# A change to a kernel

A Trainium2 kernel in raw Bass. Each change is traced through the code before it is run; then its result is given, and at the end why.

## The inputs

From the reference program:

~~~python
kernel_name = 'mk_xattn_ffn_d1_seqx_r8_f1d4cc'
~~~

The reference program's inputs, by name, type and shape:

~~~text
x: float32 [16, 64, 512]
ctx_4096: float32 [16, 64, 512]
fside_Bx32xSxS2_0: float32 [16, 32, 64, 64]
mask_BxSxS2_bk0: bool [16, 64, 64]
L0_xattn_Wq: float32 [512, 4096]
L0_xattn_Wk: float32 [512, 4096]
L0_xattn_Wv: float32 [512, 4096]
L0_xattn_Wo: float32 [4096, 512]
L0_ffn_base_W: float32 [512, 512]
L0_ffn_base_b: float32 [512]
L0_ffn_router_W: float32 [15, 512]
L0_ffn_router_b: float32 [15]
L0_ffn_A: float32 [8, 16, 512]
L0_ffn_B: float32 [8, 512, 16]
L0_ffn_expert_map: int32 [15]
~~~

## The kernel

This version passes the check below. Parts that the changes do not touch are left out, as marked.

~~~python
from contextlib import ExitStack
import concourse.bass as bass
from concourse import mybir
F32 = mybir.dt.float32
F32R = mybir.dt.float32r
U32 = mybir.dt.uint32
U8 = mybir.dt.uint8
I32 = mybir.dt.int32
ALU = mybir.AluOpType
ACT = mybir.ActivationFunctionType
AX = mybir.AxisListType
P = 128
B, S, D, H, DH = 16, 64, 512, 32, 128
T = B * S
NT = T // P
DC = D // P
HALF = T // 2
NB = B // 2
NP = H // 2
E, R, NR = 8, 16, 15
ER = E * R
ARW = 256
SCALE = float(DH) ** -0.5
LORA_SCALE = 2.0
EPS = 1e-5
NEG = -1e30
SLOT = {1: 0, 2: 1, 6: 2, 7: 3, 5: 4, 3: 5, 4: 6}
PROD = {k: p for p, k in SLOT.items()}
TW = {2: 1, 3: 0, 4: 2, 6: 3}
RAW = {0: (0, 0), 1: (1, 0), 5: (1, 1)}
NV, NK, NQ = 16, 16, 16
NBLK = NV + NK + NQ
NSET = 4 + NK + NQ
Q0 = NV + NK - 1
QA = NV + NK
def is_q(n):
    return n == Q0 or n > QA
def block_of_q(m):
    return QA + m if m else Q0
def wset(n):
    return n // 4 if n < NV else n - 12
def last_of(w):
    return 4 * w + 3 if w < 4 else w + 12
def tokens_of(n):
    return n if n < 4 else (n + 1) % 4
ORDER = [(1, 1), (0, 2), (1, 2), (0, 4), (0, 3), (0, 7), (1, 6), (1, 7), (2, 1), (2, 2), (1, 5), (1, 3), (2, 6),
# ... lines 47 to 52 left out
DONE = {step: i + 1 for i, step in enumerate(ORDER)}
FIRST_TURN = [0, 1, 4, 6, 10, 12, 14, 16]
SECOND_TURN = [2, 3, 5, 7, 11, 13, 15, 17]
AGAIN = (8, 9)
NTURN = 18
SUM_ORDER = [1, 2, 3, 0, 4, 5, 6, 7]
NFW = DC + DC // 2 + 1
NX = 4
NRB = NT // 2
RB = 11
BASE = 16512
def xattn_ffn(nc, x, ctx_in, bias_in, mask_in, Wq, Wk, Wv, Wo, base_W, base_b, router_W, router_b,
# ... lines 65 to 77 left out
    v_hbm = nc.dram_tensor("v_hbm", (H // 4, NT, P, 4 * DH), F32).ap()
    k_hbm = nc.dram_tensor("k_hbm", (H, P, T), F32).ap()
    with ExitStack() as stack:
        def at(name, offset, shape, dt=F32):
            return nc.alloc_sbuf_tensor_at(name, shape, dt, offset=BASE + offset)
        def bank(name):
            return stack.enter_context(nc.psum_tensor(name, [P, 512], F32))
        def sem(name):
            return stack.enter_context(nc.semaphore(name))
# ... lines 87 to 121 left out
        ar = [at("ar_hi", R2, [P, DC, ARW], F32R), at("ar_lo", R2 + 4096, [P, DC, ARW], F32R)]
# ... lines 123 to 136 left out
        b12 = [at("b12_hi", R4 + 16384, [P, 2, HALF], F32R), at("b12_lo", R4 + 20480, [P, 2, HALF], F32R)]
# ... lines 138 to 177 left out
        pG = [pP[0], pP[1], pO[0], pO[1]]
# ... lines 179 to 183 left out
        def x_bank(n):
            return pP[0] if n > QA else (pP[0], pY[0])[n % 2]
        def y_bank(n):
            return pP[1] if n > QA else (pP[1], pY[1])[n % 2]
        def first_turn(j):
            return (pS, pO[0])[j % 2]
        def second_turn(j):
            return (pT_, pO[1])[j % 2]
# ... lines 192 to 210 left out
        b12_h, b12_l, a21_h, a21_l = sem("b12_h"), sem("b12_l"), sem("a21_h"), sem("a21_l")
# ... lines 212 to 228 left out
        def ffn_weight(n, part):
            src = pW[n]
            if n < DC // 2:
                c = 2 * n
                return (ar[part][:, c:c + 2, 0:ER + NR],
                        src[:, :].rearrange("p (c n) -> p c n", c=2)[:, :, 0:ER + NR])
            if n < NFW - 1:
                return fw[part][:, n - DC // 2, :], src[:, :]
            return bt[part][:, :], src[:, :]
        def of_parity(o, slot, i):
            return o[:, slot, :].rearrange("p (t i q) -> p t i q", i=2, q=S)[:, :, i, :]
        def raw_of(w):
            return (wv_raw, HALF) if w < 4 else (wk_raw[w % 2], DH)
        def raw_block(w, r, c):
            raw, width = raw_of(w)
            return raw[:, 2 * r:2 * r + 2, c * width:(c + 1) * width]
        def tw_of(w):
            return twv if w < 4 else twk
        def w_source(w, slot):
            return tw_of(w)[:, TW[slot], :, :] if slot in TW else raw_block(w, *RAW[slot])
        def w_part(w, part):
            return ((wv_hi, wv_lo) if w < 4 else (wk_hi, wk_lo))[part]
        def a_part(j, part):
            return ((co_hi, co_lo) if j < 4 else (xo_hi, xo_lo))[part]
        def tile_cols(j):
            return slice(j % 4 * P, (j % 4 + 1) * P)
        def piece(n, i):
            if is_q(n):
                return q[:, i % 2, i // 2 * HALF:(i // 2 + 1) * HALF]
            return stage[n % 2][i][:, :]
        def wait_piece(eng, n, i):
            if not is_q(n):
                if n >= 2:
                    eng.wait_ge(put[n % 2][i], 16 * (n // 2))
            elif n > QA:
                eng.wait_ge(s_full, 2 * (n - QA) - 1 + i % 2)
        def wait_raw(eng, w, *blocks):
            if w == 0:
                for r, c in blocks:
                    eng.wait_ge(ld_v0[r][c], 16)
            elif w < 4:
                eng.wait_ge(ld_wv, 16 * w)
            else:
                eng.wait_ge(ld_wk[w % 2], 16 * ((w - 4) // 2 + 1))
        def next_set(n):
            return wset(n + 1) if n + 1 < NBLK and wset(n + 1) != wset(n) else None
        def late_set(n):
            return wset(n) if n > 0 and wset(n - 1) != wset(n) else None
        def prep_at(n):
            if 18 <= n < 30 and n % 3 == 0:
                return 4 + (n - 18) // 3
            return None
        @block.sync
        def _(sp):
            def load_wv0(r, c):
                sp.dma_start(raw_block(0, r, c), wv_d[:, 2 * r:2 * r + 2, c * HALF:(c + 1) * HALF]
                             ).then_inc(ld_v0[r][c], 16)
            def load_ctx(t):
                sp.dma_start(ctx[:, t, :], ctx_d[:, t, :]).then_inc(ld_ctx[t], 16)
            def load_wv(w):
                sp.wait_ge(w_lo[5], w)
                sp.wait_ge(tw_made, 4 * w)
                sp.dma_start(wv_raw[:, :, :], wv_d[:, :, 2 * w * HALF:2 * (w + 1) * HALF]).then_inc(ld_wv, 16)
            def load_wk(w):
                if w >= 6:
                    sp.wait_ge(w_lo[5], w - 1)
                    sp.wait_ge(tw_made, 4 * (w - 1))
                n = w + 12
                src, m = (wq_d, max(n - QA, 0)) if is_q(n) else (wk_d, min(n - NV, NK - 1))
                sp.dma_start(wk_raw[w % 2][:, :, :], src[:, :, 2 * m * DH:2 * (m + 1) * DH]
                             ).then_inc(ld_wk[w % 2], 16)
            def load_bias(h):
                for f in range(2):
                    for i in range(2):
                        sp.dma_start(bias[h % 2][64 * f:64 * f + 64, i::2, :], bias_d[f, i, h]
                                     ).then_inc(ld_bias[h % 2], 16)
            def load_wo(i):
                sp.dma_start(wo_raw[:, :, :], wo_d[:, 2 * i:2 * i + 2, :]).then_inc(ld_wo, 16)
            def load_k(i):
                sp.dma_start(k[:, :, :], k_hbm[2 * i:2 * i + 2].rearrange("h p t -> p h t")).then_inc(ld_k, 16)
            def load_v(i):
                sp.dma_start(v[:, :, :], v_hbm[i // 2, :, :, i % 2 * 2 * DH:(i % 2 + 1) * 2 * DH]
                             .rearrange("t p n -> p t n")).then_inc(ld_v, 16)
            def store(n, i, made_):
                sp.wait_ge(made_, n + 1)
                if n < NV:
                    dst = v_hbm[n // 4 * 2 + i % 2, tokens_of(n) + 4 * (i // 2)]
                else:
                    dst = k_hbm[min(n - NV, NK - 1) * 2 + i % 2, :, i // 2 * HALF:(i // 2 + 1) * HALF]
                sp.dma_start(dst, stage[n % 2][i][:, :]).then_inc(put[n % 2][i], 16)
# ... lines 319 to 329 left out
            for n in range(QA):
                if n == Q0:
                    for i in range(4):
                        sp.wait_ge(put[1][i], 16 * (Q0 // 2))
                        sp.wait_ge(put[0][i], 16 * (NV // 2 + 1))
                    load_k(0)
                if 0 < n:
# ... lines 337 to 417 left out
            def rstd_of(n):
                pool.wait_ge(ve_made, n + 1)
                b = n % NX
                nc.gpsimd.tensor_tensor(rstd[:, b:b + 1], ve[:, b:b + 1], mhalf[:, :], ALU.pow).then_inc(rstd_made, 1)
# ... lines 422 to 441 left out
            def add_mask(h):
                pool.wait_ge(ld_bias[h % 2], 64 * (h // 2 + 1))
                b = bias[h % 2]
                nc.gpsimd.tensor_tensor(b[:, :, :], b[:, :, :], madd[:, :, :], ALU.add).then_inc(bias_made, 1)
# ... lines 446 to 473 left out
        def _(act):
            act.wait_ge(made0, 2)
            nc.scalar.activation(warm[:, :], mhalf[:, :], ACT.Exp).then_inc(warmed, 1)
            def copy_p1(n):
                act.wait_ge(prod, DONE[n, 1])
                if n >= 2:
                    act.wait_ge(c11_made, n)
                nc.scalar.copy(c1_s[:, :], x_bank(n)[:, :]).then_inc(c1_made, 1)
            def copy_u(n):
                act.wait_ge(prod, DONE[n, 6])
                if n >= 2:
                    act.wait_ge(c21_made, n - 1)
                nc.scalar.copy(u_s[n % 2][:, :], x_bank(n)[:, :]).then_inc(u_made, 1)
            def copy_v(n):
                act.wait_ge(prod, DONE[n, 5])
                if n >= 1:
                    act.wait_ge(c22_made, n)
                nc.scalar.copy(v_s[:, :], x_bank(n)[:, :]).then_inc(v_made, 1)
            def copy_c12(n):
                act.wait_ge(prod, DONE[n, 3])
                wait_piece(act, n, 1)
                nc.scalar.copy(piece(n, 1), x_bank(n)[:, :]).then_inc(c12_made, 1)
            def higher(w, slot):
                if w >= 1 and w != 4:
                    act.wait_ge(prod, DONE[last_of(w - 1), PROD[slot]])
                if slot in TW:
                    act.wait_ge(tw_made, 4 * w + 1 + TW[slot])
                else:
                    wait_raw(act, w, RAW[slot])
                nc.scalar.copy(w_part(w, 0)[:, slot, :, :], w_source(w, slot)).then_inc(w_hi[slot], 1)
            def first_high(j):
                act.wait_ge(turned, FIRST_TURN[j] + 1)
                nc.scalar.copy(a_part(j, 0)[:, 0:2, :, tile_cols(j)],
                               first_turn(j)[:, :].rearrange("p (k c t) -> p k c t", k=2, c=2)).then_inc(a01_hi, 1)
            def rows_out(j):
                act.wait_ge(turned, AGAIN[1] + 1 if j == 0 else SECOND_TURN[j] + 1)
                if j != 1:
                    act.wait_ge(sum_step, 4 * SUM_ORDER.index(j))
                nc.scalar.copy(low[j // 4][:, :, :], second_turn(j)[:, :].rearrange("p (c t) -> p c t", c=DC)
                               ).then_inc(low_made, 1)
            def last_high(j):
                cols = tile_cols(j)
                act.wait_ge(turned, SECOND_TURN[j] + 1)
                nc.scalar.copy(a_part(j, 0)[:, 6, :, cols],
                               second_turn(j)[:, 2 * P:4 * P].rearrange("p (c t) -> p c t", c=2)).then_inc(a6_hi, 1)
            def sums_high(j):
                act.wait_ge(sum_step, 4 * (SUM_ORDER.index(j) + 1))
                nc.scalar.copy(a_part(j, 0)[:, 2:6, :, tile_cols(j)], sums_a[j // 4][:, :, :, :]).then_inc(as_hi, 1)
            def piece_of_first(i, p, bank_, made_):
                act.wait_ge(prod, DONE[0, p])
                nc.scalar.copy(piece(0, i), bank_[:, :]).then_inc(made_, 1)
            first_high(0)
            higher(0, 0)
            first_high(1)
            higher(0, 1)
            last_high(0)
            act.wait_ge(turned, SECOND_TURN[0] + 1)
            nc.scalar.copy(a21[0][:, :, :], second_turn(0)[:, 0:2 * P].rearrange("p (c t) -> p c t", c=2)
                           ).then_inc(a21_h, 1)
            wait_raw(act, 0, (0, 1))
            nc.scalar.copy(b12[0][:, :, :], raw_block(0, 0, 1)).then_inc(b12_h, 1)
            rows_out(1)
            last_high(1)
            piece_of_first(0, 2, pP[0], c11_made)
            copy_p1(1)
            higher(0, 5)
            sums_high(1)
            piece_of_first(2, 4, pP[1], c21_made)
            higher(0, 3)
            piece_of_first(1, 3, pP[0], c12_made)
            higher(0, 2)
            piece_of_first(3, 7, pP[1], c22_made)
            first_high(2)
            copy_u(1)
            rows_out(2)
            last_high(2)
            higher(0, 4)
            copy_p1(2)
            sums_high(2)
            copy_v(1)
            higher(0, 6)
            copy_c12(1)
            copy_u(2)
            first_high(3)
            rows_out(3)
            last_high(3)
            copy_v(2)
            sums_high(3)
            for n in range(3, QA):
                w, late, j = next_set(n), late_set(n), prep_at(n)
                copy_p1(n)
                if w is not None:
# ... lines 566 to 588 left out
                if w is not None:
                    higher(w, 4)
            def exp(h):
                act.wait_ge(sub_made, h + 1)
                nc.scalar.activation(pr[h % 2][:, :, :], pr[h % 2][:, :, :], ACT.Exp).then_inc(exp_made, 1)
            def turned_p(h):
                act.wait_ge(t_full, h + 1)
                if h >= 2:
                    act.wait_ge(o_full, 2 * (h - 1))
                nc.scalar.copy(pT[h % 2][:, :, :], pT_of[h % 2][:, :].rearrange("p (j q) -> p j q", q=64)
                               ).then_inc(t_made, 1)
            def o_high(h):
                i, s = h // 2, h % 2
                for n in range(2):
                    act.wait_ge(o_full, 2 * h + n + 1)
                    if s == 0 and n == 0 and i >= 1:
                        act.wait_ge(y_full, NT * i)
                    nc.scalar.copy(of_parity(oT[0], s, n), pO_of[s][n][:, :].rearrange("p (t q) -> p t q", q=S)
                                   ).then_inc(o_hi, 1)
            def wo_high(i):
                act.wait_ge(ld_wo, 16 * (i + 1))
                if i >= 2:
                    act.wait_ge(y_full, NT * (i - 1))
                nc.scalar.copy(wo[i % 2][0][:, :, :], wo_raw[:, :, :]).then_inc(wo_h, 1)
            def split_ffn(n):
                act.wait_ge(fw_full, n + 1)
                dst, src = ffn_weight(n, 0)
                if n == NFW - 1:
                    nc.scalar.mul(dst, src, LORA_SCALE).then_inc(fw_hi, 1)
                else:
                    nc.scalar.copy(dst, src).then_inc(fw_hi, 1)
            n, w, late = QA, next_set(QA), late_set(QA)
            copy_p1(n)
            higher(w, 0)
            copy_c12(n - 1)
            higher(late, 5)
            higher(w, 1)
            higher(late, 6)
            copy_u(n)
            higher(w, 2)
            exp(0)
            higher(w, 3)
            copy_v(n)
            higher(w, 4)
            copy_c12(n)
            higher(w, 5)
            exp(1)
            higher(w, 6)
            n, w = QA + 1, next_set(QA + 1)
            copy_p1(n)
            higher(w, 0)
            higher(w, 1)
            copy_u(n)
            higher(w, 2)
            higher(w, 3)
            wo_high(0)
            copy_v(n)
            higher(w, 4)
            copy_c12(n)
            higher(w, 5)
            higher(w, 6)
            def higher_of(w, slot):
                if w is not None:
                    higher(w, slot)
            for i in range(NP - 2):
# ... lines 654 to 660 left out
                copy_p1(n)
                exp(h + 2)
                higher_of(w, 0)
                exp(h + 3)
                higher_of(w, 1)
                copy_u(n)
                higher_of(w, 2)
                higher_of(w, 3)
                copy_v(n)
                higher_of(w, 4)
                wo_high(i + 1)
# ... lines 672 to 674 left out
            h = 2 * (NP - 2)
            turned_p(h)
            turned_p(h + 1)
            o_high(h)
            o_high(h + 1)
            exp(h + 2)
            split_ffn(0)
            split_ffn(1)
            exp(h + 3)
            split_ffn(2)
            split_ffn(3)
            wo_high(NP - 1)
            turned_p(h + 2)
            turned_p(h + 3)
            split_ffn(4)
            split_ffn(5)
            o_high(h + 2)
            o_high(h + 3)
            split_ffn(6)
            for i in range(NT + 1):
                if i < NT:
                    b = i % NX
                    act.wait_ge(shift_made, i + 1)
                    if i >= NX:
                        act.wait_ge(turned, NTURN + i - NX + 1)
                    nc.scalar.activation(xn2[:, b, :], y[:, i, :], ACT.Identity, scale=rstd[:, b:b + 1],
                                         bias=shift[:, b:b + 1]).then_inc(xn2_made, 1)
                if i >= 1:
                    t = i - 1
                    act.wait_ge(turned, NTURN + t + 1)
                    nc.scalar.copy(xT_hi[:, :, t * P:(t + 1) * P],
                                   pTurn[t % 2][:, :].rearrange("p (c t) -> p c t", c=DC)).then_inc(turned_hi, 1)
            for n in range(NT // NRB):
# ... lines 708 to 710 left out
            for t in range(NT):
                act.wait_ge(hwT_full, t + 1)
                nc.scalar.copy(hwT_hi[:, t % 2, :], pTurn[t % 2][:, 0:P]).then_inc(hwT_h, 1)
        @block.vector
        def _(dve):
            def lower(dst, src, hi, done):
                nc.vector.tensor_tensor(dst, src, hi.bitcast(F32), ALU.subtract).then_inc(done, 1)
            def lower_w(w, slot):
                dve.wait_ge(w_hi[slot], w + 1)
                lower(w_part(w, 1)[:, slot, :, :], w_source(w, slot), w_part(w, 0)[:, slot, :, :], w_lo[slot])
            def make_c11(n):
                dve.wait_ge(prod, DONE[n, 2])
                dve.wait_ge(c1_made, n)
                wait_piece(dve, n, 0)
                nc.vector.tensor_tensor(piece(n, 0), y_bank(n)[:, :], c1_s[:, :], ALU.add).then_inc(c11_made, 1)
            def make_c22(n):
                dve.wait_ge(prod, DONE[n, 7])
                dve.wait_ge(v_made, n)
                wait_piece(dve, n, 3)
                nc.vector.tensor_tensor(piece(n, 3), y_bank(n)[:, :], v_s[:, :], ALU.add).then_inc(c22_made, 1)
            def make_c21(n):
                dve.wait_ge(prod, DONE[n, 4])
                wait_piece(dve, n, 2)
                nc.vector.tensor_tensor(piece(n, 2), y_bank(n)[:, :], u_s[n % 2][:, :], ALU.add).then_inc(c21_made, 1)
            def first_low(j):
                cols = tile_cols(j)
                dve.wait_ge(a01_hi, j + 1)
                lower(a_part(j, 1)[:, 0:2, :, cols], first_turn(j)[:, :].rearrange("p (k c t) -> p k c t", k=2, c=2),
                      a_part(j, 0)[:, 0:2, :, cols], a01_lo)
            def last_low(j):
                cols = tile_cols(j)
                dve.wait_ge(a6_hi, j + 1)
                lower(a_part(j, 1)[:, 6, :, cols], second_turn(j)[:, 2 * P:4 * P].rearrange("p (c t) -> p c t", c=2),
                      a_part(j, 0)[:, 6, :, cols], a6_lo)
            def sums_of_a(j):
                low_, s, k = low[j // 4], sums_a[j // 4], SUM_ORDER.index(j)
                one = first_turn(j)[:, :].rearrange("p (k c t) -> p k c t", k=2, c=2)
                dve.wait_ge(low_made, k + 1)
                if k >= 1:
                    dve.wait_ge(as_lo, k)
                nc.vector.tensor_tensor(s[:, 2, :, :], low_[:, 0:2, :], low_[:, 2:4, :], ALU.add).then_inc(sum_step, 1)
                if j >= 3:
                    first_low(j)
                dve.wait_ge(sum_step, 4 * k + 1)
                nc.vector.tensor_tensor(s[:, 0, :, :], s[:, 2, :, :], one[:, 0, :, :], ALU.subtract
                                        ).then_inc(sum_step, 1)
                nc.vector.tensor_tensor(s[:, 1, :, :], one[:, 0, :, :], low_[:, 0:2, :], ALU.subtract
                                        ).then_inc(sum_step, 1)
                dve.wait_ge(sum_step, 4 * k + 2)
                nc.vector.tensor_tensor(s[:, 3, :, :], one[:, 1, :, :], s[:, 0, :, :], ALU.subtract
                                        ).then_inc(sum_step, 1)
                if j >= 1:
                    last_low(j)
            def sums_low(j):
                cols = tile_cols(j)
                dve.wait_ge(as_hi, SUM_ORDER.index(j) + 1)
                lower(a_part(j, 1)[:, 2:6, :, cols], sums_a[j // 4][:, :, :, :], a_part(j, 0)[:, 2:6, :, cols], as_lo)
            def sums(n, t):
                nc.vector.bn_stats(st[:, n % NX, :], y[:, t, :]).then_inc(ln_step, 1)
            def aggregate(n):
                nc.vector.bn_aggr(mv[:, n % NX, :], st[:, n % NX, :]).then_inc(ln_step, 1)
            def plus_eps(n):
                b = n % NX
                nc.vector.tensor_scalar(ve[:, b:b + 1], mv[:, b, 1:2], EPS, None, ALU.add
                                        ).then_inc(ve_made, 1)
            def moments(n):
                dve.wait_ge(ln_step, 2 * n + 1)
                aggregate(n)
            def add_eps(n):
                dve.wait_ge(ln_step, 2 * n + 2)
                plus_eps(n)
            def moments_of_x(n):
                for m, t in ((2 * n, n), (2 * n + 1, n + 4)):
                    dve.wait_ge(ld_x[t], 16)
                    sums(m, t)
                for m in (2 * n, 2 * n + 1):
                    dve.wait_ge(ln_step, 4 * n + m - 2 * n + 1)
                    aggregate(m)
                for m in (2 * n, 2 * n + 1):
                    dve.wait_ge(ln_step, 4 * n + m - 2 * n + 3)
                    plus_eps(m)
            def normalise(n):
                for m, t in ((2 * n, n), (2 * n + 1, n + 4)):
                    b = m % NX
                    dve.wait_ge(rstd_made, m + 1)
                    if m >= NX:
                        dve.wait_ge(turned, 10 + m - NX + 1)
                    nc.vector.tensor_scalar(xn[:, b, :], y[:, t, :], mv[:, b, 0:1], rstd[:, b:b + 1],
                                            ALU.subtract, ALU.mult).then_inc(xn_made, 1)
            def first_t3():
                for rc in ((0, 1), (1, 1)):
                    dve.wait_ge(ld_v0[rc[0]][rc[1]], 16)
                nc.vector.tensor_tensor(twv[:, 0, :, :], raw_block(0, 1, 1), raw_block(0, 0, 1), ALU.subtract
                                        ).then_inc(tw_made, 1)
            def first_t2():
                dve.wait_ge(tw_made, 1)
                nc.vector.tensor_tensor(twv[:, 1, :, :], twv[:, 0, :, :], raw_block(0, 0, 0), ALU.add
                                        ).then_inc(tw_made, 1)
            def first_t1():
                nc.vector.tensor_tensor(twv[:, 2, :, :], raw_block(0, 0, 1), raw_block(0, 0, 0), ALU.subtract
                                        ).then_inc(tw_made, 1)
            def first_t4():
                dve.wait_ge(tw_made, 2)
                nc.vector.tensor_tensor(twv[:, 3, :, :], raw_block(0, 1, 0), twv[:, 1, :, :], ALU.subtract
                                        ).then_inc(tw_made, 1)
            lower_w(0, 0)
            first_low(0)
            first_low(1)
            lower_w(0, 1)
            dve.wait_ge(a21_h, 1)
            last_low(0)
            lower(a21[1][:, :, :], second_turn(0)[:, 0:2 * P].rearrange("p (c t) -> p c t", c=2), a21[0][:, :, :],
                  a21_l)
            dve.wait_ge(b12_h, 1)
            lower(b12[1][:, :, :], raw_block(0, 0, 1), b12[0][:, :, :], b12_l)
            sums_of_a(1)
            lower_w(0, 5)
            sums_low(1)
            first_t3()
            first_t2()
            lower_w(0, 3)
            lower_w(0, 2)
            make_c11(1)
            first_low(2)
            first_t1()
            first_t4()
            lower_w(0, 4)
            sums_of_a(2)
            make_c11(2)
            sums_low(2)
            lower_w(0, 6)
            make_c22(1)
            sums_of_a(3)
            make_c21(1)
            make_c22(2)
            sums_low(3)
            for n in range(3, QA):
                w, late, j = next_set(n), late_set(n), prep_at(n)
                if w is not None:
                    lower_w(w, 0)
                if late is not None:
                    lower_w(late, 5)
                make_c11(n)
                if w is not None:
                    lower_w(w, 1)
                make_c21(n - 1)
                if late is not None:
                    lower_w(late, 6)
                if j is not None:
                    sums_of_a(j)
                if w is not None:
                    lower_w(w, 2)
                    lower_w(w, 3)
                if j is not None:
                    sums_low(j)
                if n == 5:
                    sums_of_a(0)
                make_c22(n)
                if n == 5:
                    sums_low(0)
# ... lines 871 to 879 left out
                if 17 <= n < 29 and n % 3 == 2:
                    normalise((n - 17) // 3)
            def split_ffn(n):
                dve.wait_ge(fw_hi, n + 1)
                dst, src = ffn_weight(n, 1)
                hi, _ = ffn_weight(n, 0)
                if n == NFW - 1:
                    nc.vector.scalar_tensor_tensor(out=dst, in0=src, scalar=LORA_SCALE, in1=hi.bitcast(F32),
                                                   op0=ALU.mult, op1=ALU.subtract).then_inc(fw_lo, 1)
                else:
                    lower(dst, src, hi, fw_lo)
            last_pair = NP - 1
            def add_tile(pair, t):
                if pair < 0:
                    return
                dve.wait_ge(y_full, pair * NT + (t + 1))
                src = pL[t % 4] if pair == last_pair else pY[t % 2]
                nc.vector.tensor_tensor(y[:, t, :], y[:, t, :], src[:, :], ALU.add).then_inc(y_added, 1)
            def biased(h):
                dve.wait_ge(s_full, h + 1)
                dve.wait_ge(bias_made, h + 1)
                if h >= 2:
                    dve.wait_ge(t_full, h - 1)
                nc.vector.scalar_tensor_tensor(out=pr[h % 2][:, :, :],
                                               in0=pY[h % 2][:, :].rearrange("p (b k) -> p b k", k=S),
                                               scalar=SCALE, in1=bias[h % 2][:, :, :], op0=ALU.mult,
                                               op1=ALU.add).then_inc(s_read, 1)
            def largest(h):
                dve.wait_ge(s_read, h + 1)
                nc.vector.tensor_reduce(mx[h % 2][:, :], pr[h % 2][:, :, :], AX.X, ALU.max).then_inc(sm_step, 1)
            def less_max(h):
                dve.wait_ge(sm_step, 8 * (h // 2) + h % 2 + 1)
                nc.vector.tensor_tensor(pr[h % 2][:, :, :], pr[h % 2][:, :, :],
                                        mx[h % 2][:, :].unsqueeze(2).to_broadcast([P, NB, S]),
                                        ALU.subtract).then_inc(sub_made, 1)
            def add_up(h):
                c = 8 * (h // 2) + 3 * (h % 2) + 2
                dve.wait_ge(exp_made, h + 1)
                nc.vector.tensor_reduce(sm[h % 2][:, :], pr[h % 2][:, :, :], AX.X, ALU.add).then_inc(sm_step, 1)
                dve.wait_ge(sm_step, c + 1)
                nc.vector.reciprocal(rs[h % 2][:, :], sm[h % 2][:, :]).then_inc(sm_step, 1)
                dve.wait_ge(sm_step, c + 2)
                nc.vector.tensor_tensor(rs[h % 2][:, :], rs[h % 2][:, :], some[:, :], ALU.mult).then_inc(sm_step, 1)
            def weights(h):
                dve.wait_ge(sm_step, 8 * (h // 2) + 3 * (h % 2) + 5)
                nc.vector.tensor_tensor(pr[h % 2][:, :, :], pr[h % 2][:, :, :],
                                        rs[h % 2][:, :].unsqueeze(2).to_broadcast([P, NB, S]),
                                        ALU.mult).then_inc(p_made, 1)
            def o_low(h, n):
                s = h % 2
                dve.wait_ge(o_hi, 2 * h + n + 1)
                lower(of_parity(oT[1], s, n), pO_of[s][n][:, :].rearrange("p (t q) -> p t q", q=S),
                      of_parity(oT[0], s, n), o_lo)
            def lower_wo(i):
                dve.wait_ge(wo_h, i + 1)
                hi, lo = wo[i % 2]
                lower(lo[:, :, :], wo_raw[:, :, :], hi[:, :, :], wo_l)
            def lower_of(w, slot):
                if w is not None:
                    lower_w(w, slot)
            n, w, late = QA, next_set(QA), late_set(QA)
            lower_w(w, 0)
            lower_w(late, 5)
            make_c11(n)
            lower_w(w, 1)
            make_c21(n - 1)
            lower_w(late, 6)
            biased(0)
            lower_w(w, 2)
            largest(0)
            biased(1)
            less_max(0)
            largest(1)
            lower_w(w, 3)
            less_max(1)
            make_c22(n)
            lower_w(w, 4)
            add_up(0)
            lower_w(w, 5)
            make_c21(n)
            n, w2 = QA + 1, next_set(QA + 1)
            weights(0)
            lower_w(w, 6)
            lower_w(w2, 0)
            make_c11(n)
            add_up(1)
            lower_w(w2, 1)
            weights(1)
            lower_w(w2, 2)
            lower_w(w2, 3)
            make_c22(n)
            lower_w(w2, 4)
            lower_wo(0)
            lower_w(w2, 5)
            make_c21(n)
            lower_w(w2, 6)
            for i in range(NP - 2):
# ... lines 977 to 987 left out
                o_low(h + 1, 0)
                make_c11(n)
                o_low(h + 1, 1)
                lower_of(w, 0)
                add_up(h + 2)
                weights(h + 2)
                add_up(h + 3)
# ... lines 995 to 1028 left out
            biased(h + 3)
            split_ffn(0)
            largest(h + 3)
            add_tile(i, 0)
            split_ffn(1)
            less_max(h + 3)
            add_tile(i, 1)
            add_up(h + 2)
            add_tile(i, 2)
            weights(h + 2)
            add_tile(i, 3)
            add_up(h + 3)
            split_ffn(2)
            add_tile(i, 4)
            weights(h + 3)
            split_ffn(3)
            add_tile(i, 5)
            add_tile(i, 6)
            add_tile(i, 7)
            lower_wo(NP - 1)
            o_low(h + 2, 0)
            o_low(h + 2, 1)
            split_ffn(4)
            split_ffn(5)
            o_low(h + 3, 0)
            o_low(h + 3, 1)
            split_ffn(6)
            dve.wait_ge(sel_made, E)
            for part in range(2):
                ins = nc.vector.memset(ar[part][:, :, ER + NR:ARW].bitcast(U32), 0)
            ins.then_inc(sel_made, 1)
            def chain(ins, n):
                ins.then_inc(r_step, 1)
                dve.wait_ge(r_step, n + 1)
            def two(bank_):
                return bank_[:, :].rearrange("p (t n) -> p t n", t=2)
            def keep(k):
                n = k * RB
                tiles = slice(k * NRB, (k + 1) * NRB)
                dve.wait_ge(g_full, (k + 1) * NRB)
                for i in (2 * k, 2 * k + 1):
                    ins = nc.vector.tensor_tensor(lg[:, 2 * i:2 * i + 2, :], two(pG[i])[:, :, ER:ER + NR],
                                                  rb[:, :].unsqueeze(1).to_broadcast([P, 2, NR]), ALU.add)
                    chain(ins, n + i - 2 * k)
# ... lines 1073 to 1120 left out
            def lower_hw(t):
                dve.wait_ge(hwT_h, t + 1)
                lower(hwT_lo[:, t % 2, :], pTurn[t % 2][:, 0:P], hwT_hi[:, t % 2, :], hwT_l)
            def plus_bb(t):
                nc.vector.tensor_tensor(y[:, t, :], y[:, t, :], bb[:, :], ALU.add).then_inc(yb_made, 1)
# ... lines 1126 to 1142 left out
        def _(pe):
            def product(bank_, pairs, first=True, last=True, read_between=False):
                terms = [(a[i], b[j]) for a, b in pairs for i, j in ((0, 0), (1, 0), (0, 1))]
                for n, (a, b) in enumerate(terms):
                    mm = nc.tensor.matmul(bank_, a, b, start=first and n == 0, stop=last and n == len(terms) - 1,
                                          skip_group_check=read_between)
                return mm
            def of_slots(j, slot, w):
                cols, hi, lo = tile_cols(j), w_part(w, 0), w_part(w, 1)
                return [((co_hi[:, slot, c, cols], co_lo[:, slot, c, cols]), (hi[:, slot, c, :], lo[:, slot, c, :]))
                        for c in range(2)]
            def times(n, p):
                w, slot = wset(n), SLOT[p]
                pe.wait_ge(w_lo[slot], w + 1)
                if n < 4 or n in (7, Q0):
                    j = 7 if n == Q0 else n % 7
                    if 2 <= slot <= 5:
                        pe.wait_ge(as_lo, SUM_ORDER.index(j) + 1)
                    else:
                        pe.wait_ge(a6_lo if slot == 6 else a01_lo, j + 1)
                if p in (1, 2):
                    before = n - 1 if n > QA else n - 2
                    if n == 2:
                        pe.wait_ge(c12_made if p == 1 else c22_made, 1)
                    elif before >= 0:
                        pe.wait_ge(c12_made if p == 1 else c21_made, before + 1)
                else:
                    pe.wait_ge({6: c1_made, 7: c11_made, 5: u_made, 3: v_made, 4: c22_made}[p],
                               n + 1 if p in (7, 4) else n)
                hi, lo = w_part(w, 0), w_part(w, 1)
                if n < NV:
                    pairs = of_slots(tokens_of(n), slot, w)
                else:
                    ah, al = (xo_hi, xo_lo) if is_q(n) else (co_hi, co_lo)
                    pairs = [((hi[:, slot, c, :], lo[:, slot, c, :]), (ah[:, slot, c, :], al[:, slot, c, :]))
                             for c in range(2)]
                dst = (x_bank if p in (1, 6, 5, 3) else y_bank)(n)
                product(dst[:, :], pairs, first=p in (1, 2, 7), last=p in (2, 3, 4), read_between=True).then_inc(prod, 1)
            def turn(src, dst):
                for c in range(DC):
                    mm = nc.tensor.transpose(dst[:, c * P:(c + 1) * P], src[:, c * P:(c + 1) * P], ident[:, :])
                mm.then_inc(turned, 1)
            def turn_ctx(t, dst):
                pe.wait_ge(ld_ctx[t], 16)
                turn(ctx[:, t, :], dst)
            def turn_pair(j):
# ... lines 1189 to 1198 left out
                else:
# ... lines 1200 to 1202 left out
                    turn(xn[:, (m + 1) % NX, :], second_turn(j))
            def warm_up(count):
                for _ in range(count):
                    nc.tensor.transpose(pY[1][:, 0:P], ident[:, :], ident[:, :])
            pe.wait_ge(made, 1)
            cols0 = tile_cols(0)
            a21_b12 = [((a21[0][:, c, :], a21[1][:, c, :]), (b12[0][:, c, :], b12[1][:, c, :])) for c in range(2)]
            a11_b12 = [((co_hi[:, 0, c, cols0], co_lo[:, 0, c, cols0]), (b12[0][:, c, :], b12[1][:, c, :]))
                       for c in range(2)]
            a21_b11 = [((a21[0][:, c, :], a21[1][:, c, :]), (wv_hi[:, 0, c, :], wv_lo[:, 0, c, :])) for c in range(2)]
            a22_b21 = [((co_hi[:, 6, c, cols0], co_lo[:, 6, c, cols0]), (wv_hi[:, 1, c, :], wv_lo[:, 1, c, :]))
                       for c in range(2)]
            a12_b22 = [((co_hi[:, 1, c, cols0], co_lo[:, 1, c, cols0]), (wv_hi[:, 5, c, :], wv_lo[:, 5, c, :]))
                       for c in range(2)]
            a22_b22 = [((co_hi[:, 6, c, cols0], co_lo[:, 6, c, cols0]), (wv_hi[:, 5, c, :], wv_lo[:, 5, c, :]))
                       for c in range(2)]
            warm_up(8)
            turn_ctx(0, first_turn(0))
            warm_up(4)
            turn_ctx(1, first_turn(1))
            warm_up(8)
            pe.wait_ge(w_lo[0], 1)
            pe.wait_ge(a01_lo, 1)
            product(pP[0][:, :], of_slots(0, 0, 0), last=False)
            times(1, 1)
            turn_ctx(4, second_turn(0))
            pe.wait_ge(w_lo[1], 1)
            product(pP[0][:, :], of_slots(0, 1, 0), first=False).then_inc(prod, 1)
            times(1, 2)
            turn_ctx(5, second_turn(1))
            pe.wait_ge(a21_l, 1)
            product(pP[1][:, :], a21_b11, last=False)
            pe.wait_ge(a6_lo, 1)
            product(pP[1][:, :], a22_b21, first=False).then_inc(prod, 1)
            pe.wait_ge(c11_made, 1)
            pe.wait_ge(b12_l, 1)
            product(pP[0][:, :], a11_b12, last=False)
            pe.wait_ge(w_lo[5], 1)
            product(pP[0][:, :], a12_b22, first=False).then_inc(prod, 1)
            pe.wait_ge(c21_made, 1)
            product(pP[1][:, :], a21_b12, last=False)
            product(pP[1][:, :], a22_b22, first=False).then_inc(prod, 1)
            turn_pair(2)
            times(1, 6)
# ... lines 1247 to 1271 left out
            def scores(h):
                m, s = h // 2, h % 2
                n = block_of_q(m)
                if s == 0:
                    pe.wait_ge(ld_k, 16 * (m + 1))
                pe.wait_ge(c12_made if s else c11_made, n + 1)
                if m == 0:
                    pe.wait_ge(c21_made if s else c12_made, Q0 + 1)
                elif m == 1:
                    pe.wait_ge(s_read, s + 1)
                else:
                    pe.wait_ge(y_added, NT * (m - 1) - 1 + s)
                for blk in range(NB):
                    if blk == NB // 2:
                        pe.wait_ge(c22_made if s else c21_made, n + 1)
                    for half in range(2):
                        b = 4 * (blk // 2) + 2 * half + blk % 2
                        mm = nc.tensor.matmul(pY[s][64 * half:64 * half + 64, blk * S:(blk + 1) * S],
                                              q[:, s, b * S:(b + 1) * S], k[:, s, b * S:(b + 1) * S],
                                              start=True, stop=True)
                mm.then_inc(s_full, 1)
            def turn_p(h):
                pe.wait_ge(p_made, h + 1)
                if h >= 2:
                    pe.wait_ge(o_lo, 4 * (h // 2))
                for j in range(NB // 2):
                    mm = nc.tensor.transpose(pT_of[h % 2][:, j * P:(j + 1) * P],
                                             pr[h % 2][:, 2 * j:2 * j + 2, :].rearrange("p a k -> p (a k)"), ident[:, :])
                mm.then_inc(t_full, 1)
            def times_v(h):
                s = h % 2
                if s == 0:
                    pe.wait_ge(ld_v, 16 * (h // 2 + 1))
                    pe.wait_ge(t_made, h + 1)
                else:
                    pe.wait_ge(t_made, h + 1)
                for t in range(NT):
                    for d in range(2):
                        for i in range(2):
                            rows = slice(64 * i, 64 * i + 64)
                            mm = nc.tensor.matmul(pO_of[s][i][64 * d:64 * d + 64, t * S:(t + 1) * S],
                                                  v[rows, t, s * DH + 64 * d:s * DH + 64 * d + 64],
                                                  pT[s][rows, t, :], start=True, stop=True)
                            if t == NT - 1 and d == 1:
                                mm.then_inc(o_full, 1)
            def times_wo(pair, t, heads=(0, 1)):
                if pair < last_pair:
                    if t == 0:
                        pe.wait_ge(wo_l, pair + 1)
                        pe.wait_ge(o_lo, 4 * (pair + 1))
                    if t < 2:
                        pe.wait_ge(s_read, 2 * pair + 3 + t)
                    else:
                        pe.wait_ge(y_added, pair * NT + t - 1)
                dst = pL[t % 4] if pair == last_pair else pY[t % 2]
                cols = slice(t * P, (t + 1) * P)
                o, w = oT, wo[pair % 2]
                mm = product(dst[:, :], [((o[0][:, i, cols], o[1][:, i, cols]), (w[0][:, i, :], w[1][:, i, :]))
                                         for i in heads], first=heads[0] == 0, last=heads[-1] == 1)
                if heads[-1] == 1:
                    mm.then_inc(y_full, 1)
            def ffn_weights(n):
                dst = pW[n]
                if n == 0:
                    pe.wait_ge(ld_a, 32)
                    pe.wait_ge(c12_made, NBLK)
                    pe.wait_ge(c21_made, NBLK)
                elif n == DC // 2:
                    pe.wait_ge(ld_ffn, 16 * (1 + DC))
                if n >= 2:
                    pe.wait_ge(fw_lo, n - 1)
                if n < DC // 2:
                    for i in range(2):
                        c = 2 * n + i
                        nc.tensor.transpose(dst[:, i * ARW:i * ARW + ER], a_raw[:, c * P:(c + 1) * P],
                                            ident[:, :])
                        mm = nc.tensor.transpose(dst[:, i * ARW + ER:i * ARW + ER + NR],
                                                 r_raw[:, c * P:(c + 1) * P], ident[0:NR, 0:NR])
                elif n < NFW - 1:
                    d = n - DC // 2
                    for o in range(DC):
                        mm = nc.tensor.transpose(dst[:, o * P:(o + 1) * P], bw_raw[:, o, d * P:(d + 1) * P],
                                                 ident[:, :])
                else:
                    for o in range(DC):
                        mm = nc.tensor.transpose(dst[:, o * P:(o + 1) * P], b_raw[:, o, :], ident[:, :])
                mm.then_inc(fw_full, 1)
            n = QA
            times(n, 1)
            times(n - 1, 3)
            times(n, 2)
            times(n - 1, 4)
            times(n, 6)
            scores(0)
            scores(1)
            for p in (7, 5, 3, 4):
                times(n, p)
            for p in (1, 2, 6, 7, 5, 3, 4):
                times(n + 1, p)
            for i in range(NP - 2):
                n = QA + 2 + i
                h = 2 * i
                turn_p(h)
                turn_p(h + 1)
                scores(h + 2)
                scores(h + 3)
                times_v(h)
                times_v(h + 1)
                for p in (1, 2, 6, 7):
# ... lines 1381 to 1396 left out
            scores(h + 2)
            times_v(h)
            times_v(h + 1)
            scores(h + 3)
            ffn_weights(0)
            ffn_weights(1)
            for t in range(4):
                times_wo(i, t)
            ffn_weights(2)
            ffn_weights(3)
            for t in range(4, NT):
                times_wo(i, t)
            turn_p(h + 2)
            turn_p(h + 3)
            ffn_weights(4)
            ffn_weights(5)
            times_v(h + 2)
            times_v(h + 3)
            ffn_weights(6)
            def turn_last(t):
                pe.wait_ge(xn2_made, t + 1)
                if t >= 2:
                    pe.wait_ge(turned_lo, t - 1)
                turn(xn2[:, t % NX, :], pTurn[t % 2])
            def xt_parts(t):
                cols = slice(t * P, (t + 1) * P)
                return [(xT_hi[:, c, cols], xT_lo[:, c, cols]) for c in range(DC)]
            def h_and_logits(t):
                pe.wait_ge(turned_lo, t + 1)
                if t == 0:
                    pe.wait_ge(fw_lo, NFW)
                    pe.wait_ge(sel_made, E + 1)
                product(pG[t // 2][:, t % 2 * ARW:(t % 2 + 1) * ARW],
                        [(xt, (ar[0][:, c, :], ar[1][:, c, :])) for c, xt in enumerate(xt_parts(t))]
                        ).then_inc(g_full, 1)
            def base(t):
                if t >= 4:
                    pe.wait_ge(out_made, t - 3)
                elif t >= 2:
                    pe.wait_ge(hw_made, NRB)
                product(pF[t % 4][:, :], [(xt, (fw[0][:, c, :], fw[1][:, c, :])) for c, xt in enumerate(xt_parts(t))],
                        last=False)
            def turn_hw(t):
                pe.wait_ge(hw_made, t + 1)
                if t >= 2:
                    pe.wait_ge(hwT_l, t - 1)
                nc.tensor.transpose(pTurn[t % 2][:, 0:P], hw[:, t, :], ident[:, :]).then_inc(hwT_full, 1)
            def lora(t):
                pe.wait_ge(hwT_l, t + 1)
                product(pF[t % 4][:, :], [((hwT_hi[:, t % 2, :], hwT_lo[:, t % 2, :]), (bt[0][:, :], bt[1][:, :]))],
                        first=False).then_inc(f_full, 1)
            pe.wait_ge(wo_l, last_pair + 1)
# ... lines 1449 to 1481 left out
_INS = ["x", "ctx_4096", "fside_Bx32xSxS2_0", "mask_BxSxS2_bk0", "L0_xattn_Wq", "L0_xattn_Wk", "L0_xattn_Wv",
        "L0_xattn_Wo", "L0_ffn_base_W", "L0_ffn_base_b", "L0_ffn_router_W", "L0_ffn_router_b", "L0_ffn_A",
        "L0_ffn_B", "L0_ffn_expert_map"]
def kernel(**inputs):
# ... lines 1486 to 1491 left out
    for name in _INS:
        a = _np.ascontiguousarray(inputs[name])
        arrays[f"in_{name}"] = a
        args.append(nc.dram_tensor(f"in_{name}", a.shape, _mybir.dt.from_np(a.dtype), kind="ExternalInput").ap())
    out = nc.dram_tensor("out_0", (B, S, D), _mybir.dt.float32, kind="ExternalOutput").ap()
# ... lines 1497 to 1500 left out
~~~

## The check

Each version is built for the chip and then run in the instruction-level simulator with its race detector on. The run must end, and the outputs must be finite and agree with the reference within bounds. A version can fail by a data race, a semaphore race, a deadlock, NaN or inf, wrong values, a read of memory that it has not written, or a refusal by the build. The simulator fills memory that was never written with NaN and refuses most reads of bytes that still belong to an earlier tile.

## Change 1, to the kernel above

~~~diff
--- before.py
+++ after.py
@@ -20,6 +20,7 @@
 E, R, NR = 8, 16, 15
 ER = E * R
 ARW = 256
+GW = 144
 SCALE = float(DH) ** -0.5
 LORA_SCALE = 2.0
 EPS = 1e-5
@@ -526,22 +527,22 @@
             higher(0, 0)
             first_high(1)
             higher(0, 1)
+            wait_raw(act, 0, (0, 1))
+            nc.scalar.copy(b12[0][:, :, :], raw_block(0, 0, 1)).then_inc(b12_h, 1)
+            higher(0, 5)
             last_high(0)
             act.wait_ge(turned, SECOND_TURN[0] + 1)
             nc.scalar.copy(a21[0][:, :, :], second_turn(0)[:, 0:2 * P].rearrange("p (c t) -> p c t", c=2)
                            ).then_inc(a21_h, 1)
-            wait_raw(act, 0, (0, 1))
-            nc.scalar.copy(b12[0][:, :, :], raw_block(0, 0, 1)).then_inc(b12_h, 1)
             rows_out(1)
             last_high(1)
             piece_of_first(0, 2, pP[0], c11_made)
             copy_p1(1)
-            higher(0, 5)
+            higher(0, 3)
             sums_high(1)
             piece_of_first(2, 4, pP[1], c21_made)
-            higher(0, 3)
+            higher(0, 2)
             piece_of_first(1, 3, pP[0], c12_made)
-            higher(0, 2)
             piece_of_first(3, 7, pP[1], c22_made)
             first_high(2)
             copy_u(1)
@@ -549,8 +550,8 @@
             last_high(2)
             higher(0, 4)
             copy_p1(2)
+            copy_v(1)
             sums_high(2)
-            copy_v(1)
             higher(0, 6)
             copy_c12(1)
             copy_u(2)
@@ -626,10 +627,10 @@
             higher(late, 6)
             copy_u(n)
             higher(w, 2)
-            exp(0)
             higher(w, 3)
             copy_v(n)
             higher(w, 4)
+            exp(0)
             copy_c12(n)
             higher(w, 5)
             exp(1)
@@ -684,13 +685,13 @@
             split_ffn(2)
             split_ffn(3)
             wo_high(NP - 1)
+            split_ffn(4)
             turned_p(h + 2)
             turned_p(h + 3)
-            split_ffn(4)
             split_ffn(5)
+            split_ffn(6)
             o_high(h + 2)
             o_high(h + 3)
-            split_ffn(6)
             for i in range(NT + 1):
                 if i < NT:
                     b = i % NX
@@ -813,22 +814,22 @@
                 dve.wait_ge(tw_made, 2)
                 nc.vector.tensor_tensor(twv[:, 3, :, :], raw_block(0, 1, 0), twv[:, 1, :, :], ALU.subtract
                                         ).then_inc(tw_made, 1)
+            first_low(0)
             lower_w(0, 0)
-            first_low(0)
             first_low(1)
             lower_w(0, 1)
+            dve.wait_ge(b12_h, 1)
+            lower(b12[1][:, :, :], raw_block(0, 0, 1), b12[0][:, :, :], b12_l)
+            first_t3()
             dve.wait_ge(a21_h, 1)
             last_low(0)
             lower(a21[1][:, :, :], second_turn(0)[:, 0:2 * P].rearrange("p (c t) -> p c t", c=2), a21[0][:, :, :],
                   a21_l)
-            dve.wait_ge(b12_h, 1)
-            lower(b12[1][:, :, :], raw_block(0, 0, 1), b12[0][:, :, :], b12_l)
+            first_t2()
+            lower_w(0, 5)
             sums_of_a(1)
-            lower_w(0, 5)
+            lower_w(0, 3)
             sums_low(1)
-            first_t3()
-            first_t2()
-            lower_w(0, 3)
             lower_w(0, 2)
             make_c11(1)
             first_low(2)
@@ -846,11 +847,14 @@
             sums_low(3)
             for n in range(3, QA):
                 w, late, j = next_set(n), late_set(n), prep_at(n)
+                if n < NV:
+                    make_c11(n)
                 if w is not None:
                     lower_w(w, 0)
                 if late is not None:
                     lower_w(late, 5)
-                make_c11(n)
+                if n >= NV:
+                    make_c11(n)
                 if w is not None:
                     lower_w(w, 1)
                 make_c21(n - 1)
@@ -944,22 +948,22 @@
             lower_w(w, 1)
             make_c21(n - 1)
             lower_w(late, 6)
+            lower_w(w, 2)
+            lower_w(w, 3)
             biased(0)
-            lower_w(w, 2)
+            make_c22(n)
             largest(0)
             biased(1)
             less_max(0)
             largest(1)
-            lower_w(w, 3)
             less_max(1)
-            make_c22(n)
             lower_w(w, 4)
-            add_up(0)
             lower_w(w, 5)
             make_c21(n)
             n, w2 = QA + 1, next_set(QA + 1)
+            add_up(0)
+            lower_w(w, 6)
             weights(0)
-            lower_w(w, 6)
             lower_w(w2, 0)
             make_c11(n)
             add_up(1)
@@ -1044,12 +1048,11 @@
             split_ffn(3)
             add_tile(i, 5)
             add_tile(i, 6)
+            split_ffn(4)
             add_tile(i, 7)
             lower_wo(NP - 1)
             o_low(h + 2, 0)
             o_low(h + 2, 1)
-            split_ffn(4)
-            split_ffn(5)
             o_low(h + 3, 0)
             o_low(h + 3, 1)
             split_ffn(6)
@@ -1218,9 +1221,8 @@
                        for c in range(2)]
             warm_up(8)
             turn_ctx(0, first_turn(0))
-            warm_up(4)
+            warm_up(14)
             turn_ctx(1, first_turn(1))
-            warm_up(8)
             pe.wait_ge(w_lo[0], 1)
             pe.wait_ge(a01_lo, 1)
             product(pP[0][:, :], of_slots(0, 0, 0), last=False)
@@ -1361,11 +1363,12 @@
             times(n - 1, 3)
             times(n, 2)
             times(n - 1, 4)
-            times(n, 6)
+            for p in (6, 7, 5):
+                times(n, p)
             scores(0)
             scores(1)
-            for p in (7, 5, 3, 4):
-                times(n, p)
+            times(n, 3)
+            times(n, 4)
             for p in (1, 2, 6, 7, 5, 3, 4):
                 times(n + 1, p)
             for i in range(NP - 2):
@@ -1406,13 +1409,14 @@
             ffn_weights(3)
             for t in range(4, NT):
                 times_wo(i, t)
+                if t == 5:
+                    ffn_weights(4)
             turn_p(h + 2)
             turn_p(h + 3)
-            ffn_weights(4)
             ffn_weights(5)
+            ffn_weights(6)
             times_v(h + 2)
             times_v(h + 3)
-            ffn_weights(6)
             def turn_last(t):
                 pe.wait_ge(xn2_made, t + 1)
                 if t >= 2:
@@ -1426,8 +1430,8 @@
                 if t == 0:
                     pe.wait_ge(fw_lo, NFW)
                     pe.wait_ge(sel_made, E + 1)
-                product(pG[t // 2][:, t % 2 * ARW:(t % 2 + 1) * ARW],
-                        [(xt, (ar[0][:, c, :], ar[1][:, c, :])) for c, xt in enumerate(xt_parts(t))]
+                product(pG[t // 2][:, t % 2 * ARW:t % 2 * ARW + GW],
+                        [(xt, (ar[0][:, c, 0:GW], ar[1][:, c, 0:GW])) for c, xt in enumerate(xt_parts(t))]
                         ).then_inc(g_full, 1)
             def base(t):
                 if t >= 4:
~~~

### Trace

1. The diff, in order.
 - New constant `GW = 144`.
 - ACT prologue: `b12` copy and `higher(0, 5)` go before `last_high(0)`; `higher(0, 3)` and `higher(0, 2)` each go earlier (w_hi, b12_h).
 - ACT: `copy_v(1)` before `sums_high(2)`.
 - ACT at QA: `exp(0)` after `higher(w, 4)`.
 - ACT tail: `split_ffn(4)` before `turned_p(h + 2)`, `split_ffn(6)` before `o_high` (fw_hi).
 - DVE prologue: `first_low(0)` first; b12 low, `first_t3`, `first_t2`, `lower_w(0, 5)`, `lower_w(0, 3)` moved.
 - DVE loop: `make_c11(n)` first for n < 16.
 - DVE at QA: `lower_w(w, 2)`, `lower_w(w, 3)` before `biased(0)`; `make_c22`, `add_up(0)`, `lower_w(w, 6)` moved.
 - DVE tail: `split_ffn(4)` before `add_tile(i, 7)`; the lines `split_ffn(4)` and `split_ffn(5)` after `o_low(h + 2, 1)` removed (fw_lo).
 - PE: `warm_up` counts; `scores(0)`, `scores(1)` after products 6, 7, 5; `ffn_weights(4)` after `times_wo(i, 5)`, `ffn_weights(6)` before `times_v`; `h_and_logits` narrowed to GW columns.

2. Do the prologue moves form a cycle? DVE `first_low(0)` needs a01_hi 1, ACT's first copy. `last_high(0)` needs turned 3, that is `turn_ctx(4)` after `times(1, 1)`, which needs w_lo[0] and a01_lo 2; DVE gives these before its b12_h and a21_h waits. `sums_of_a(1)` needs low_made 1 from `rows_out(1)`, on turned 4, which PE reaches after w_lo[1]. ACT `higher(0, 3)` needs tw_made 1 (`first_t3`), `higher(0, 2)` needs tw_made 2 (`first_t2`), both now earlier on DVE. `lower_w(0, 3)` before `sums_low(1)` waits for `higher(0, 3)`, which stands ahead of `sums_high(1)` on ACT. No cycle.

3. Can the reload of `wv_raw` overtake a reader? tw_made 4 is `first_t4`, still behind the b12 low part and the other early readers on DVE; the late slots 2, 3, 4 and 6 read `twv`. The b12 high copy is covered by the b12_h wait on DVE. Closed.

4. `copy_v(1)` needs prod DONE[1,5] = 11. ORDER up to there is (1,1),(0,2),(1,2),(0,4),(0,3),(0,7),(1,6),(1,7),(2,1),(2,2),(1,5). (2,1) and (2,2) use slots 0 and 1 and a01_lo 3; (1,5) uses slot 4, as_lo 1 (j = 1) and u_made 1. None needs `sums_high(2)`. Closed as far as the printed products show; the interleaved turns are left out.

5. DVE loop, n = 4: `make_c11(4)` waits DONE[4,2] and c1_made 4. Product (4,2) uses w_lo[1] of set 1, lowered in iteration 3, and c21_made 3 from `make_c21(2)` in iteration 3. `lower_w(1, 5)` serves (4,3), a later need. At n = 15, `lower_w(w, 0)` serves n = 16. The order of ORDER there is left out, but no dependency of (n,2) points at the two passed calls.

6. QA = 32. Do scores share banks with the products moved ahead? `x_bank(32)` is pP[0], `y_bank(32)` is pP[1]; scores write pY. `scores(0)` waits c11_made 32, c12_made 32, then c21_made 32, all from Q0 = 31, and `scores(1)` adds c22_made 32. The relative order of products 6, 7, 5, 3, 4 is unchanged, so DONE still counts rightly.

7. The engines around QA: `lower_w(21, 3)` needs `higher(21, 3)`, which needs DONE[32,7], issued by PE before scores. `make_c22(32)` needs v_made 32: `copy_v(32)` on DONE[32,5], ahead of `exp(0)` on ACT. `exp(0)` needs sub_made 1, after `make_c22`. sm_step: the two `largest` give 2, `add_up(0)` waits 3 and 4 and ends at 5, `weights(0)` waits 5. No cycle.

8. GW: the logits occupy ER:ER + NR = 128:143, inside 144, and each half starts at 0 or 256 of a 512-column bank. The operand slice `ar[...][:, c, 0:GW]` has column 143 zeroed by the memset from ER + NR, awaited through sel_made E + 1. `keep` reads 128:143 in the printed lines; the rest of `keep` is left out. The warm-up transposes only write pY[1].

9. The tail, fw_lo by hand. NFW = 4 + 2 + 1 = 7, so weights 0..6. PE: `ffn_weights(4)` needs fw_lo 3, `ffn_weights(5)` fw_lo 4, `ffn_weights(6)` fw_lo 5. DVE calls now printed: `split_ffn(0)`, (1), (2), (3), then `split_ffn(4)` before `add_tile(i, 7)`, so fw_lo reaches 5 and `ffn_weights(6)` proceeds. ACT's `split_ffn(4)` follows `wo_high(15)`, which needs y_full 112, long met; turned_p 30 and 31 precede ACT's 5 and 6. All these waits are met. The list behind pW is left out, so bank sharing of the earlier `ffn_weights(4)` cannot be settled.

10. Where did DVE's `split_ffn(5)` go? The hunk `-1044,12 +1048,11` removes two lines and adds one; `split_ffn(5)` reappears nowhere in the diff. After `o_low(h + 3, 1)` DVE issues `split_ffn(6)`, which waits fw_hi 7; ACT still runs 0..6, so it proceeds and fw_lo becomes 6. Is a seventh increment elsewhere? In the passing code the printed calls 0..6 already give seven, one for each weight; the printed increments of fw_lo are only inside this `split_ffn`, and no hunk adds a call.

11. Who waits for seven? `h_and_logits(0)`: `if t == 0: pe.wait_ge(fw_lo, NFW)`, that is fw_lo >= 7. It stays at 6. PE stops there for ever, so g_full is never raised, `keep(0)` on DVE waits `g_full` 4, and the output is never completed. The low part `fw[1][:, 1, :]` is also never written, but `base`'s products, its readers, lie behind the stuck wait if they follow the first logits; the order in lines 1449 to 1481 is left out.

12. Ranking: the hang on fw_lo 7 against 6 holds on every schedule. A PSUM clash from the earlier `ffn_weights` is only possible and rests on unseen lines. A read of unwritten `fw` low data would need `base` to precede `h_and_logits(0)`, which alone carries the printed wait for the weights. The forecast is a deadlock at the first router and LoRA product.

Verdict before the run: it deadlocks (chance of passing: 2 in 100).

### Result

The version deadlocked.

~~~text
DeadlockException: Deadlock detected!
simulate(): machine quiescent with 10 timeline(s) still parked — deadlock:
  Core 0: PE is stuck at I-11215 (EventSemaphore, just before kernel.py:1150): fw_lo (Sem209) is 6 and must be >= 7. Everything found on this core that adds to it has run; DVE I-5304 (TensorScalarPtr, kernel.py:891) is the last in program order.
  Core 0: DVE is stuck at I-5376 (TensorTensor, kernel.py:718): turned_hi (Sem154) is 3 and must be >= 4. ACT I-3123 (TensorCopy, kernel.py:706) would add 1, but ACT is stuck at it; 4 more instructions would add to it.
  Core 0: SP is stuck at I-823 (DMACopy, kernel.py:409): out_made (Sem220) is 0 and must be >= 1. DVE I-5469 (TensorTensor, kernel.py:1142) would add 1, but comes 59 instructions after I-5376, where DVE is stuck; 7 more instructions would add to it.
  Core 0: ACT is stuck at I-3123 (TensorCopy, kernel.py:706): turned (Sem153) is 21 and must be >= 22. PE I-11233 (Matmult, kernel.py:1186) would add 1, but comes 17 instructions after I-11215, where PE is stuck; 4 more instructions would add to it.
  Core 0: PL is stuck at I-1352 (TensorTensor, kernel.py:422): ve_made (Sem148) is 15 and must be >= 16. DVE I-5383 (TensorScala
~~~

## Trying a fix

Steps 10 and 11 found this fault: DVE's dropped `split_ffn(5)` leaves fw_lo at 6, while PE waits for `NFW` = 7. The ACT, DVE and SP stops follow from PE's; the PL line is cut. The call goes before `o_low(h + 2, 0)`.

~~~diff
--- before.py
+++ after.py
@@ -1052,4 +1052,5 @@
             add_tile(i, 7)
             lower_wo(NP - 1)
+            split_ffn(5)
             o_low(h + 2, 0)
             o_low(h + 2, 1)
~~~

DVE again makes seven increments, in order, and fills `fw[1][:, 1, :]`. The restored call needs fw_hi 6, which ACT gives before `o_high(h + 2)`, from `ffn_weights(5)`, which needs only fw_lo 4; no cycle. The remaining risk is a fault behind the old stop: the narrowed logits in left-out lines of `keep`, or a pW bank clash. The old run passed the moved `ffn_weights` calls, so the clash seems unlikely. Chance of passing: 91 in 100.

The patched version passed the check.

The pass confirms that the missing increment was the fault and that no fault behind the old stop shows in the simulator; the patched version was not run on a chip. It cures the fault and keeps every move of the change. By the printed waits the original place, after `o_low(h + 2, 1)`, would also do. The forecast's "fills `fw[1][:, 1, :]`" is false: for n = 5 the slice is `fw[1][:, 3, :]`.

## Why change 1 failed

A wait that no remaining increment can satisfy never ends. The Trainium skill's page on debugging hangs lists unsatisfiable semaphore waits as a cause, so a chip would hang too (not run). Before the change, DVE made one `split_ffn` call for each FFN weight, and the wait in `h_and_logits(0)` counted on exactly that. The restored call also writes data that nobody else writes.

The trace in hindsight. The forecast was right. Steps 10 and 11 decided it: `split_ffn(5)` "reappears nowhere in the diff", and "It stays at 6".

Step 11 is false in one detail: "the low part `fw[1][:, 1, :]` is also never written". With DC = 4, `n - DC // 2` for n = 5 is 3, so the slice is `fw[1][:, 3, :]`; the verdict does not depend on it.

The possible PSUM clash from the earlier `ffn_weights(4)` rested on left-out pW lines. The patched version keeps that placement and passes, so the simulator objects to none of it. Its pass likewise answers the doubts over the left-out rest of ORDER and `keep`, without settling the chip.

To carry over. When a change moves calls that each raise a semaphore once, list the calls left by argument and compare their count with the final wait; here six remained against `NFW` = 7.
